# A change to a kernel

A Trainium2 kernel in raw Bass. Each change is traced through the code before it is run; then its result is given, and at the end why.

## The inputs

From the reference program:

~~~python
kernel_name = 'mk_prb_d2_jaxref_r8_318fe0'
~~~

The reference program's inputs, by name, type and shape:

~~~text
L0_attn_x: float32 [8, 256, 128]
L0_attn_gamma: float32 [1, 1, 128]
L0_attn_beta: float32 [1, 1, 128]
L0_attn_w_qkv: float32 [128, 384]
L0_attn_w_out: float32 [128, 128]
L0_attn_b_out: float32 [128]
L0_ffn_norm_scale: float32 [128]
L0_ffn_w_router: float32 [8, 128]
L0_ffn_w_up: float32 [8, 512, 128]
L0_ffn_w_down: float32 [8, 128, 256]
L1_attn_gamma: float32 [128]
L1_attn_w_q: float32 [128, 1024]
L1_attn_w_kv: float32 [128, 2048]
L1_attn_null_kv: float32 [16, 4, 64]
L1_attn_q_scale: float32 [64]
L1_attn_k_scale: float32 [64]
L1_attn_w_out: float32 [1024, 128]
L1_ffn_gate_w: float32 [8, 128]
L1_ffn_w13_weight: float32 [8, 512, 128]
L1_ffn_w2_weight: float32 [8, 128, 256]
~~~

## The kernel

This version passes the check below. Parts that the changes do not touch are left out, as marked.

~~~python
from contextlib import ExitStack
import numpy as np
import concourse.bass as bass
from concourse import mybir
F32 = mybir.dt.float32
F32R = mybir.dt.float32r
U32 = mybir.dt.uint32
ALU = mybir.AluOpType
ACT = mybir.ActivationFunctionType
AX = mybir.AxisListType
P = 128
B, S, D = 8, 256, 128
T = S // P
E = 8
HID = 256
HB = HID // P
# ... lines 17 to 19 left out
HP = H1 // 2
NULL = 2
# ... lines 22 to 24 left out
HALF = 8
STEPS = T * HP
ROUND = STEPS + 5
# ... lines 28 to 41 left out
    def at(self, b, name):
        if isinstance(b, int):
            b = min(b, B - 1)
        return self.sem, b * self.per + (2 * self.per + self.index[name])
def experts_at(p, m0, m1):
    first = range(E) if m0 else []
    second = [8, 10, 12, 14, 16, 17, 18, 19] if m0 else [1, 3, 5, 7, 9, 11, 13, 15]
    out = [(0, p)] if p in first else []
    return out + [(1, second.index(p))] if m1 and p in second else out
def moe_order(before, at):
    out = []
    for e in range(E + 1):
        out += [f"{n}{e - 1}" for n in before if e]
        out += [f"{n}{e}" for n in at if e < E]
    return out
def build(nc, x, w_small, w_up0, w_dn0, w_qkv1, w_out1, w_up1, w_dn1, null_k, null_v, consts, distance, out):
    ctx = ExitStack()
    with ctx:
# ... lines 60 to 65 left out
        def progress(name, names):
            return Progress(sem(name), names)
        small = sb("small", [P, SMALL_COLS])
        cst = sb("cst", [P, CONST_COLS])
        up_h = [sb(f"up_h{i}", [P, E, 2 * HID], F32R) for i in range(2)]
        up_l = [sb(f"up_l{i}", [P, E, 2 * HID], F32R) for i in range(2)]
        down = [sb(f"down{i}", [P, E, HB, D]) for i in range(2)]
        qkv1 = sb("qkv1", [P, 3 * HD1])
        wout1 = sb("wout1", [P, HP, D])
        bias = sb("bias", [P, H1, S])
        nkw = sb("nkw", [NULL * H1, 2, DH1])
        nk_ss = sb("nk_ss", [NULL * H1, 4])
        nkbd = sb("nkbd", [P, HP, 2 * NULL])
        nvbd = sb("nvbd", [NULL * HALF, T, HALF * DH1])
# ... lines 80 to 84 left out
        ident = cols(cst, CONST, "ident")
# ... lines 86 to 94 left out
        x_in = sb("x_in", [P, T, D])
        xn = sb("xn", [P, T, D])
        tin = sb("tin", [P, 2 * T, D])
# ... lines 98 to 101 left out
        start0 = sb("start0", [P, T, D])
        acc0 = sb("acc0", [P, T, D])
        start1 = sb("start1", [P, T, D])
        acc1 = sb("acc1", [P, T, D])
# ... lines 106 to 115 left out
        mix = sb("mix", [P, D])
        rt = [sb(f"rt{i}", [P, T, E]) for i in range(2)]
        prob = sb("prob", [P, T, E])
        gpad = sb("gpad", [P, T, E])
        gtop = sb("gtop", [P, T, E])
        gidx = sb("gidx", [P, T, E], U32)
        gidxf = sb("gidxf", [P, T, 2])
        gmask = sb("gmask", [P, T, 2, GROUPS])
        masked = sb("masked", [P, T, E])
        top = [sb(f"top{i}", [P, T, E]) for i in range(2)]
        topi = [sb(f"topi{i}", [P, T, E], U32) for i in range(2)]
        topf = [sb(f"topf{i}", [P, T, 2]) for i in range(2)]
        tw = [sb(f"tw{i}", [P, 8, T]) for i in range(2)]
        one = [sb(f"one{i}", [P, 2, T, E]) for i in range(2)]
        cw = [sb(f"cw{i}", [P, T, E]) for i in range(2)]
# ... lines 131 to 137 left out
        hid = [sb(f"hid{i}", [P, HB, S]) for i in range(2)]
        sn = sb("sn", [P, T, H1, NULL])
# ... lines 140 to 142 left out
        rl = sb("rl", [P, T, H1])
        prb = [sb(f"prb{i}", [P, 2, S]) for i in range(2)]
        prT = [sb(f"prT{i}", [P, 2, S]) for i in range(3)]
        pnd = sb("pnd", [P, HALF, NULL])
        pn = sb("pn", [P, HALF, NULL])
        pnT = sb("pnT", [NULL * HALF, P])
        o = sb("o", [P, HALF * DH1])
        oT = sb("oT", [P, 4, P])
        raw_up = [qkT[:].rearrange("p a b c -> p (a b c)"), qk[:].rearrange("p a b c -> p (a b c)")]
        dist = prb[0][:, 0]
        nk_sq = prT[0][0:NULL * H1, 0, 0:2 * DH1].rearrange("p (a d) -> p a d", a=2)
        b_gate, b_up, b_y = bank("b_gate"), bank("b_up"), bank("b_y")
        b_sim = [bank("b_simA"), bank("b_simB")]
        b_prT, b_pv, b_front = bank("b_prT"), bank("b_pv"), bank("b_front")
        turn_banks = [b_front, *b_sim]
        small_in, const_in, up0_in, dn0_in = (sem(n) for n in ("small_in", "const_in", "up0_in", "dn0_in"))
        qkv_in, wout_in, up1_in, dn1_in, null_in, dist_in = (sem(n) for n in ("qkv_in", "wout_in", "up1_in", "dn1_in", "null_in", "dist_in"))
# ... lines 160 to 173 left out
        pe_f0 = progress("pe_f0", ["T0", "qk0", "vk0", "ctx", "mix", "out0"])
        act_f0 = progress("act_f0", ["xaT", "xfT", "kexp", "vk", "mix", "topexp", "xfh"])
        pool_f0 = progress("pool_f0", ["rstd0", "rstd1", "xfl"])
        dve_f0 = progress("dve_f0", LN(0) + ["xn0"] + LN(1) + ["msq", "ms", "tin0", "start0", "nkmax", "rksum", "qsT", "ctxT",
                                                               "out0", "rt0"] + TOP(0)
                          + ["gap", "den0", "w1_0", "w2_0", "w1h", "w2h", "one0", "cw0"])
        pe_f1 = progress("pe_f1", ["T1", "logit1"] + PROJ + QKT + VS)
        act_f1 = progress("act_f1", ["xaT1", "xfT1", "rexp0", "rexp1"] + PROJ + QKT + VS + ["xfh1"])
        pool_f1 = progress("pool_f1", ["rstd2", "rstd3", "start1", "sq0", "sq1"]
                           + [f"{n}{i + j}" for i in range(8) for n, j in (("sq", 2), ("rn", 0), ("nrm", 0)) if i + j < 8] + ["xfl1"])
        dve_f1 = progress("dve_f1", LN(2) + ["xn1"] + LN(3) + ["tin1", "rt1", "nrmax", "rsum", "prob", "group",
# ... lines 185 to 191 stand in the diff
            if e:
                return layer, b, e - 1
            return (0, b + 1, E - 1) if layer else (1, b - 2, E - 1)
        def head_order(per_step):
            return [n for p in range(ROUND) for n in per_step(p)]
# ... lines 197 to 205 stand in the diff
        def dve_head_steps(p):
            out = []
# ... lines 208 to 216 stand in the diff
            out += [f"oT{h}" for h in halves_at(p, 7)]
            return out + [f"prT{p - 1}"] * (1 <= p <= STEPS)
        pe_heads = progress("pe_heads", head_order(pe_head_steps))
        dve_heads = progress("dve_heads", head_order(dve_head_steps))
        act_heads = progress("act_heads", head_order(act_head_steps))
# ... lines 222 to 229 stand in the diff
                        front1(b + 1, piece)
                    if piece % 2 == 0:
                        experts(b, p, m0, m1)
        def all_rounds(engine, parts):
            in_round(-1, *parts, m1=False, h=False)
            with engine.Fori(0, B - 2) as b:
                in_round(b, *parts)
            in_round(B - 2, *parts, f0=False)
            in_round(B - 1, *parts, m0=False, f0=False, f1=False)
        block = ctx.enter_context(nc.Block())
        @block.sync
        def _(sp):
# ... lines 242 to 246 left out
            def store(b):
                sp.wait_ge(*dve_heads.at(b, f"add{STEPS // 4 - 1}"))
                sp.wait_ge(*dve_moe[1].at(b, f"y{E - 1}"))
                sp.dma_start(out[b].rearrange("(t p) d -> p t d", p=P), acc1[:]).then_inc(out_stored, 16)
# ... lines 251 to 260 left out
            sp.dma_start(wout1[:].rearrange("p h c -> p (h c)"), w_out1).then_inc(wout_in, 16)
# ... lines 262 to 270 left out
        def _(pool):
# ... lines 272 to 274 left out
            def front0(b, k):
                if k == 0:
                    pool.wait_ge(half_set, 1)
                    pool.wait_ge(*dve_f0.at(b, "var0"))
                    nc.gpsimd.tensor_tensor(rstd[0][:, 0:T], var[0][:, 0:T], halves[:, 0:T], ALU.pow)\
                        .then_inc(*pool_f0("rstd0"))
                if k == 1:
                    pool.wait_ge(*dve_f0.at(b, "ms"))
                    nc.gpsimd.tensor_tensor(rstd[1][:], var[1][:], halves[:, 0:2 * T], ALU.pow)\
# ... lines 284 to 290 stand in the diff
                if k in (17, 18):
                    r = k - 15
                    pool.wait_ge(*dve_f1.at(b, f"var{r}"))
                    nc.gpsimd.tensor_tensor(rstd[r][:, 0:T], var[r][:, 0:T], halves[:, 0:T], ALU.pow)\
                        .then_inc(*pool_f1(f"rstd{r}"))
                if k == 22:
                    pool.wait_ge(*dve_moe[0].at(b, f"y{E - 1}"))
                    pool.wait_ge(*dve_moe[1].at(b - 1, "y0"))
                    pool.wait_ge(*dve_heads.at(b - 1, "add0"))
# ... lines 300 to 310 left out
                if 24 <= k < 32:
                    n = k - 24
                    w, t, g = piece_of(n)
                    hs = slice(g * HALF, (g + 1) * HALF)
                    pool.wait_ge(*dve_f1.at(b, f"floor{n}"))
                    nc.gpsimd.tensor_tensor(rn[:, w, t, hs], ss[:, w, t, hs], halves[:, 0:HALF], ALU.pow).then_inc(*pool_f1(f"rn{n}"))
                    part = qk[:, w, t, g * 512:g * 512 + 512].rearrange("p (h d) -> p h d", h=HALF)
                    pool.wait_ge(*pool_f1.at(b, f"rn{n}"))
                    nc.gpsimd.tensor_tensor(part, part, rn[:, w, t, hs].unsqueeze(2).to_broadcast([P, HALF, DH1]), ALU.mult)\
# ... lines 320 to 326 stand in the diff
                front0(0, k)
            pool.wait_ge(dist_in, 16)
            for h, slope in enumerate(slopes()):
                nc.gpsimd.tensor_scalar(bias[:, h], dist, slope, None, ALU.mult).then_inc(bias_set, 1)
            pool.wait_ge(null_dve, 3)
            nc.gpsimd.tensor_tensor(nk_ss[:, 2:4], nk_ss[:, 0:2], halves[0:NULL * H1, 0:2], ALU.pow).then_inc(null_pool, 1)
            pool.wait_ge(up_hi[1], 1)
# ... lines 334 to 339 left out
        def _(act):
            for prog in (act_f0, act_f1, *act_moe, act_heads):
                act.sem_inc(prog.sem, 2 * prog.per)
            def front0(b, k):
                if k == 4:
# ... lines 345 to 350 left out
                    nc.scalar.activation(xfT[:], b_front[:, S:2 * S], ACT.Copy, scale=rms_scale).then_inc(*act_f0("xfT"))
# ... lines 352 to 355 left out
                if k == 6:
                    act.wait_ge(*pe_f0.at(b, "vk0"))
                    nc.scalar.activation(vk[:].rearrange("p a t d -> p (a t d)"), b_front[:], ACT.Copy).then_inc(*act_f0("vk"))
                if k == 8:
                    act.wait_ge(*pe_f0.at(b, "mix"))
                    nc.scalar.activation(mix[:], b_front[:, 0:D], ACT.Copy).then_inc(*act_f0("mix"))
                if k == 10:
# ... lines 363 to 369 stand in the diff
                if k == 20:
                    act.wait_ge(*pe_f0.at(b + 1, "out0"))
                    act.wait_ge(*pool_f0.at(b + 1, "xfl"))
                    act.wait_ge(*pe_f1.at(b, "T1"))
                    nc.scalar.activation(xaT[:], b_front[:, 0:S], ACT.Copy, scale=gamma1).then_inc(*act_f1("xaT1"))
                    nc.scalar.activation(xfT[:], b_front[:, S:2 * S], ACT.Copy).then_inc(*act_f1("xfT1"))
                if k == 21:
# ... lines 377 to 380 left out
                if 22 <= k < 30:
# ... lines 382 to 385 left out
                    nc.scalar.activation(qk[:, n // 4, n // 2 % 2, n % 2 * 512:n % 2 * 512 + 512], b_front[:], ACT.Copy)\
                        .then_inc(*act_f1(f"proj{n}"))
                if 31 <= k < 39:
# ... lines 389 to 391 left out
                    if n == 0:
                        act.wait_ge(qscale_set, 2)
                        act.wait_ge(*pe_heads.at(b - 1, f"simB{STEPS - 1}"))
                    nc.scalar.activation(qkT[:, w, 4 * g:4 * g + 4, t * P:(t + 1) * P],
                                         turn_banks[n % 3][:].rearrange("p (h q) -> p h q", h=4), ACT.Copy,
                                         **({} if w else {"scale": qscale[:]})).then_inc(*act_f1(f"qkT{n}"))
                if 38 <= k < 42:
                    n = k - 38
                    act.wait_ge(*pe_f1.at(b, f"v{n}"))
                    if n == 0:
                        act.wait_ge(*pe_heads.at(b - 1, f"pv{STEPS - 1}"))
                    nc.scalar.activation(v[:, n // 2, n % 2 * 512:n % 2 * 512 + 512], turn_banks[(8 + n) % 3][:], ACT.Copy)\
# ... lines 404 to 414 stand in the diff
                n = P * (qt + 1)
                if p < STEPS:
                    for i, ab in enumerate("AB"):
                        h = 2 * (p % HP) + i
                        act.wait_ge(*dve_heads.at(b, f"sim{ab}{p}"))
                        nc.scalar.activation(prb[p % 2][:, i, 0:n], prb[p % 2][:, i, 0:n], ACT.Exp, scale=-1.0,
                                             bias=mneg[:, qt, h:h + 1], accum_out=lsum[:, qt, h:h + 1])\
                            .then_inc(*act_heads(f"exp{ab}{p}"))
# ... lines 423 to 433 stand in the diff
                    act.wait_ge(*pe_heads.at(b, f"prT{p1}"))
                    if p1 >= 3:
                        act.wait_ge(*pe_heads.at(b, f"pv{p1 - 3}"))
                    nc.scalar.activation(prT[p1 % 3][:, :, 0:n1], b_prT[:, 0:2 * n1].rearrange("p (a n) -> p a n", a=2),
                                         ACT.Copy).then_inc(*act_heads(f"prT{p1}"))
            for k in range(6):
                front0(0, k)
            act.wait_ge(up0_in, 16)
            nc.scalar.activation(up_h[0][:].rearrange("p e n -> p (e n)"), raw_up[0], ACT.Copy).then_inc(up_hi[0], 1)
# ... lines 443 to 445 left out
            nc.scalar.activation(up_h[1][:].rearrange("p e n -> p (e n)"), raw_up[1], ACT.Copy).then_inc(up_hi[1], 1)
            act.wait_ge(up_lo[0], 1)
            act.wait_ge(up_lo[1], 1)
            all_rounds(act, (scores, values, experts, front0, front1))
        @block.vector
        def _(dve):
            for prog in (dve_f0, dve_f1, *dve_moe, dve_heads):
                dve.sem_inc(prog.sem, 2 * prog.per)
            nc.vector.memset(gpad[:], -1.0).then_inc(pad_set, 1)
            def layer_norm_stats(b, f, r, src, eps=LN_EPS):
# ... lines 456 to 464 left out
                nc.vector.tensor_scalar(var[r][:, 0:T], mv[r][:, :, 1], eps, None, ALU.add).then_inc(*f(f"var{r}"))
# ... lines 466 to 482 left out
            def combine(b, f, i, w):
# ... lines 484 to 489 left out
                nc.vector.tensor_tensor(cw[i][:], one[i][:, 0], one[i][:, 1], ALU.add).then_inc(*f(f"cw{i}"))
            def front0(b, k):
# ... lines 492 to 494 left out
                if k == 1:
# ... lines 496 to 502 left out
                    nc.vector.scalar_tensor_tensor(out=var[1][:, T:2 * T], in0=var[1][:, T:2 * T], scalar=RMS_EPS,
                                                   in1=mv[1][:, :, 1], op0=ALU.add, op1=ALU.add).then_inc(*dve_f0("ms"))
                if k == 3:
# ... lines 506 to 511 left out
                    dve.wait_ge(*dve_moe[0].at(b - 1, "y0"))
                    nc.vector.scalar_tensor_tensor(out=start0[:], in0=xn[:], scalar=2.0, in1=x_in[:], op0=ALU.mult, op1=ALU.add)\
# ... lines 514 to 528 left out
                if k == 10:
                    dve.wait_ge(*dve_f0.at(b, "start0"))
                    dve.wait_ge(*pe_f0.at(b, "out0"))
                    nc.vector.tensor_tensor(start0[:].rearrange("p t d -> p (t d)"), b_front[:, 0:S],
                                            start0[:].rearrange("p t d -> p (t d)"), ALU.add).then_inc(*dve_f0("out0"))
                    nc.vector.tensor_copy(rt[0][:].rearrange("p t e -> p (t e)"), b_front[:, S:S + T * E])\
# ... lines 535 to 541 left out
                if k == 11:
                    dve.wait_ge(*act_f0.at(b, "topexp"))
                    nc.vector.tensor_scalar(tw[0][:, 2], tw[0][:, 1], 1.0, None, ALU.add).then_inc(*dve_f0("den0"))
# ... lines 545 to 551 left out
                if k == 17:
                    dve.wait_ge(*dve_f0.at(b, "w2h"))
                    dve.wait_ge(*dve_moe[0].at(b - 1, f"y{E - 1}"))
                    combine(b, dve_f0, 0, lambda k, t: tw[0][:, 5 + k, t:t + 1])
            def front1(b, k):
                if k == 17:
                    dve.wait_ge(*dve_moe[0].at(b, f"y{E - 1}"))
# ... lines 559 to 568 left out
                if k == 21:
                    dve.wait_ge(*pe_f1.at(b, "logit1"))
                    nc.vector.tensor_copy(rt[1][:].rearrange("p t e -> p (t e)"), b_front[:, 0:T * E]).then_inc(*dve_f1("rt1"))
# ... lines 572 to 597 left out
                if k == 24:
# ... lines 599 to 604 left out
                    nc.vector.tensor_tensor(gmask[:, :, 0], gmask[:, :, 0], gmask[:, :, 1], ALU.add).then_inc(*dve_f1("gmask"))
                    dve.wait_ge(*dve_f1.at(b, "gmask"))
                    for t in range(T):
                        ins = nc.vector.tensor_tensor(masked[:, t].rearrange("p (g e) -> p g e", g=GROUPS),
                                                      prob[:, t].rearrange("p (g e) -> p g e", g=GROUPS),
                                                      gmask[:, t, 0].unsqueeze(2).to_broadcast([P, GROUPS, E // GROUPS]), ALU.mult)
# ... lines 611 to 615 left out
                if k == 26:
                    top2_float(b, dve_f1, 1)
                    nc.vector.tensor_tensor(tw[1][:, 3], top[1][:, :, 0], top[1][:, :, 1], ALU.add).then_inc(*dve_f1("den1"))
# ... lines 619 to 626 left out
                if 23 <= k < 31:
# ... lines 628 to 630 left out
                    nc.vector.tensor_reduce(part, sq[:].rearrange("p (h d) -> p h d", h=8), AX.X, ALU.add).then_inc(*dve_f1(f"ss{n}"))
                    dve.wait_ge(*dve_f1.at(b, f"ss{n}"))
                    nc.vector.tensor_scalar(part, part, 1e-24, None, ALU.max).then_inc(*dve_f1(f"floor{n}"))
                if k == PIECES - 1:
                    dve.wait_ge(*dve_f1.at(b, "tw1"))
                    dve.wait_ge(*dve_moe[1].at(b - 1, f"y{E - 1}"))
                    combine(b, dve_f1, 1, lambda k, t: tw[1][:, 6 + k, t:t + 1])
            def expert(b, layer, e):
                f = dve_moe[layer]
                dve.wait_ge(*act_moe[layer].at(b, f"th{e}"))
# ... lines 641 to 646 stand in the diff
                f, acc, start = dve_moe[layer], (acc0, acc1)[layer], (start0, start1)[layer]
                dve.wait_ge(*pe_moe[layer].at(b, f"dn{e}"))
                if e == 0 and layer == 0:
                    dve.wait_ge(*dve_f0.at(b, "cw0"))
                    dve.wait_ge(*pool_f1.at(b - 1, "start1"))
                if e == 0 and layer == 1:
                    dve.wait_ge(*dve_f1.at(b, "cw1"))
                    dve.wait_ge(*pool_f1.at(b, "start1"))
                    dve.wait_ge(out_stored, b * 16 + 16)
                for t in range(T):
                    begin = e == 0 and not (layer and m0 and t == 0)
                    ins = nc.vector.scalar_tensor_tensor(out=acc[:, t], in0=b_y[:, t * D:(t + 1) * D],
                                                         scalar=cw[layer][:, t, e:e + 1], in1=(start if begin else acc)[:, t],
                                                         op0=ALU.mult, op1=ALU.add)
                ins.then_inc(*f(f"y{e}"))
                dve.wait_ge(*f.at(b, f"y{e}"))
            def experts(b, p, m0, m1):
                for layer, e in experts_at(p - 1, m0, m1):
                    expert_out(b + 1 - layer, layer, e, m0)
                for layer, e in experts_at(p, m0, m1):
                    expert(b + 1 - layer, layer, e)
            def scores(b, p):
                qt = p // HP
                n = P * (qt + 1)
                if p < STEPS:
                    if p % HP == 0:
                        dve.wait_ge(*pe_heads.at(b, f"null{qt}"))
                        nc.vector.tensor_tensor(sn[:, qt].rearrange("p h j -> p (h j)"), b_sim[0][:, 0:NULL * H1], null_bias[:, qt],
                                                ALU.add).then_inc(*dve_heads(f"sn{qt}"))
                        dve.wait_ge(*dve_heads.at(b, f"sn{qt}"))
                        nc.vector.tensor_tensor(nmin[:, qt], sn[:, qt, :, 0], sn[:, qt, :, 1], ALU.min)\
                            .then_inc(*dve_heads(f"nmin{qt}"))
                        dve.wait_ge(*dve_heads.at(b, f"nmin{qt}"))
                    for i, ab in enumerate("AB"):
                        h = 2 * (p % HP) + i
                        if p >= 2:
                            dve.wait_ge(*pe_heads.at(b, f"prT{p - 2}"))
                        dve.wait_ge(*pe_heads.at(b, f"sim{ab}{p}"))
                        dve.sem_inc(dve_met, 1)
                        nc.vector.tensor_tensor_reduce(prb[p % 2][:, i, 0:n], b_sim[i][:, 0:n],
                                                       bias[:, h, S - n:S], 1.0, nmin[:, qt, h:h + 1],
                                                       ALU.add, ALU.min, mneg[:, qt, h:h + 1])\
                            .then_inc(*dve_heads(f"sim{ab}{p}"))
                for half in halves_at(p, 4):
                    q, h0 = half // 2, half % 2 * HALF
                    dve.wait_ge(*dve_heads.at(b, f"simB{4 * half + 3}"))
# ... lines 693 to 700 stand in the diff
                        .then_inc(*dve_heads(f"l1_{half}"))
                    dve.wait_ge(*dve_heads.at(b, f"l1_{half}"))
                    nc.vector.tensor_tensor(rl[:, q, h0:h0 + HALF], rl[:, q, h0:h0 + HALF], lsum[:, q, h0:h0 + HALF], ALU.add)\
# ... lines 704 to 719 stand in the diff
                    dve.wait_ge(*pe_heads.at(b, f"pvn{half}"))
                    nc.vector.tensor_tensor(o[:].rearrange("p (h d) -> p h d", h=HALF),
                                            b_pv[:].rearrange("p (h d) -> p h d", h=HALF),
                                            rl[:, q, h0:h0 + HALF].unsqueeze(2).to_broadcast([P, HALF, DH1]), ALU.mult)\
                        .then_inc(*dve_heads(f"o{half}"))
            for k in range(PIECES):
                front0(0, k)
# ... lines 727 to 736 left out
            nc.vector.tensor_reduce(nk_ss[:, 0:2], nk_sq[:], AX.X, ALU.add).then_inc(null_dve, 1)
# ... lines 738 to 744 left out
            turned = b_pv[:, 0:NULL * H1].rearrange("p (h i j) -> p h i j", i=2, j=NULL)
            nc.vector.tensor_copy(nkbd[0:DH1, :, 0:NULL], turned[0:DH1, :, 0]).then_inc(null_dve, 1)
            nc.vector.tensor_copy(nkbd[DH1:P, :, NULL:2 * NULL], turned[DH1:P, :, 1]).then_inc(null_dve, 1)
            dve.wait_ge(bias_set, H1)
            all_rounds(dve, (scores, values, experts, front0, front1))
        @block.tensor
        def _(pe):
            for prog in (pe_f0, pe_f1, *pe_moe, pe_heads):
                pe.sem_inc(prog.sem, 2 * prog.per)
            def matmul3(ps, w_h, w_l, x_h, x_l, start=True):
                nc.tensor.matmul(ps, w_h, x_h, start=start, stop=False, skip_group_check=True)
                nc.tensor.matmul(ps, w_h, x_l, start=False, stop=False, skip_group_check=True)
                return nc.tensor.matmul(ps, w_l, x_h, start=False, stop=True, skip_group_check=True)
            def turn_inputs(b, f, r):
                pe.wait_ge(const_in, 16)
                pe.wait_ge(*f.at(b, f"tin{r}"))
                for i in range(2 * T):
                    ins = nc.tensor.transpose(b_front[:, i * P:(i + 1) * P], tin[:, i], ident)
                return ins
            def front0(b, k):
# ... lines 765 to 772 left out
                if k == 6:
# ... lines 774 to 776 left out
                    for t in range(T):
                        ins = nc.tensor.transpose(b_front[:, S + t * P:S + (t + 1) * P], keT[:, t * P:(t + 1) * P], ident)
# ... lines 779 to 784 left out
                if k == 8:
                    pe.wait_ge(*dve_f0.at(b, "ctxT"))
                    nc.tensor.matmul(b_front[:, 0:D], ctxT[:], wout0, start=True, stop=True).then_inc(*pe_f0("mix"))
                if k == 9:
                    pe.wait_ge(*act_f0.at(b, "mix"))
                    for t in range(T):
                        nc.tensor.matmul(b_front[:, t * D:(t + 1) * D], qsT[:, t * P:(t + 1) * P], mix[:], start=True, stop=False)
                        nc.tensor.matmul(b_front[:, t * D:(t + 1) * D], ones_row, b_out, start=False, stop=True)
                    for t in range(T):
                        ins = nc.tensor.matmul(b_front[:, S + t * E:S + (t + 1) * E], xfT[:, t * P:(t + 1) * P], router0,
                                               start=True, stop=True)
                    ins.then_inc(*pe_f0("out0"))
            def project(ps, t, c):
                tok = slice(t * P, (t + 1) * P)
                return nc.tensor.matmul(ps[:], xaT[:, tok], qkv1[:, c:c + 512], start=True, stop=True)
            def turn_bank_free(b, m):
                if m >= 3:
                    pe.wait_ge(*act_f1.at(b, f"qkT{m - 3}" if m < 11 else "v0"))
                else:
                    pe.wait_ge(*(dve_heads.at(b - 1, f"sim{'AB'[m - 1]}{STEPS - 1}") if m else act_f1.at(b, "proj7")))
            def front1(b, k):
# ... lines 806 to 808 left out
                if k == 21:
                    pe.wait_ge(*act_f1.at(b, "xfT1"))
                    for t in range(T):
                        ins = nc.tensor.matmul(b_front[:, t * E:(t + 1) * E], xfT[:, t * P:(t + 1) * P], router1, start=True, stop=True)
# ... lines 813 to 819 left out
                if 31 <= k < 39:
# ... lines 821 to 824 left out
                    for i in range(4):
                        hp = 4 * g + i
                        ins = nc.tensor.transpose(turn_banks[n % 3][:, i * P:(i + 1) * P], qk[:, w, t, hp * P:(hp + 1) * P], ident)
                    ins.then_inc(*pe_f1(f"qkT{n}"))
                if 38 <= k < 42:
                    n = k - 38
                    turn_bank_free(b, 8 + n)
# ... lines 832 to 852 stand in the diff
                        ins = nc.tensor.matmul(b_y[:, t * D:(t + 1) * D], hid[e % 2][:, a, t * P:(t + 1) * P], down[layer][:, e, a],
                                               start=(a == 0), stop=(a == HB - 1), skip_group_check=True)
# ... lines 855 to 882 stand in the diff
                        if qt:
                            pe.wait_ge(*dve_heads.at(b, f"simA{p - 1}"))
                        else:
                            pe.wait_ge(*dve_heads.at(b - 1, f"simA{STEPS - 1}"))
                            pe.wait_ge(*act_f1.at(b, "v3"))
                        for i in range(HP):
                            ins = nc.tensor.matmul(b_sim[0][:, 4 * i:4 * i + 4], qkT[:, 0, i, toks], nkbd[:, i], start=True, stop=True,
                                                   skip_group_check=True)
                        ins.then_inc(*pe_heads(f"null{qt}"))
                    for i, ab in enumerate("AB"):
                        ch = slice(i * DH1, (i + 1) * DH1)
                        if p % HP == 0 and i == 0:
                            pe.wait_ge(*dve_heads.at(b, f"sn{qt}"))
                        elif p:
                            pe.wait_ge(*dve_heads.at(b, f"sim{ab}{p - 1}"))
                        else:
# ... lines 899 to 918 stand in the diff
                            ins = nc.tensor.transpose(b_prT[:, (i * nc1 + c) * P:(i * nc1 + c + 1) * P],
                                                      prb[p1 % 2][:, i, c * P:(c + 1) * P], ident)
                    ins.then_inc(*pe_heads(f"prT{p1}"))
                if 3 <= p < STEPS + 3:
                    p3 = p - 3
                    q3 = p3 // HP
                    if p3 % 4 == 0:
                        pe.wait_ge(*(dve_heads.at(b, f"o{p3 // 4 - 1}") if p3 else dve_heads.at(b - 1, f"o{STEPS // 4 - 1}")))
                    if p3 == 0:
                        pe.wait_ge(*act_f1.at(b, "v3"))
                    pe.wait_ge(*act_heads.at(b, f"prT{p3}"))
                    for i in range(2):
                        h = 2 * (p3 % HP) + i
                        for c in range(q3 + 1):
                            ins = nc.tensor.matmul(b_pv[:, h % HALF * DH1:(h % HALF + 1) * DH1], prT[p3 % 3][:, i, c * P:(c + 1) * P],
                                                   v[:, c, h * DH1:(h + 1) * DH1], start=(p3 % 4 == 0 and i == 0 and c == 0),
                                                   stop=False, skip_group_check=True)
                    ins.then_inc(*pe_heads(f"pv{p3}"))
                for half in halves_at(p, 6):
                    pe.wait_ge(*dve_heads.at(b, f"pnT{half}"))
                    nc.tensor.matmul(b_pv[:], pnT[:], nvbd[:, half % 2], start=False, stop=True, skip_group_check=True)\
                        .then_inc(*pe_heads(f"pvn{half}"))
# ... lines 941 to 943 left out
            nc.tensor.transpose(b_pv[:, 0:NULL * H1], nkw[:].rearrange("p a d -> p (a d)"), ident[0:NULL * H1, 0:NULL * H1])\
                .then_inc(null_pe, 1)
            pe.wait_ge(null_dve, 7)
            all_rounds(pe, (scores, values, experts, front0, front1))
def table(widths):
    out, at = {}, 0
# ... lines 950 to 953 left out
SMALL, SMALL_COLS = table([("wq0", P), ("wk0", P), ("wv0", P), ("wout0", D), ("router0", E), ("router1", E), ("b_out", D),
                           ("gamma0", 1), ("beta0", 1), ("rms", 1), ("gamma1", 1), ("qs2", 1), ("ks2", 1)])
CONST, CONST_COLS = table([("ident", P), ("ones", P), ("null_bias", T * NULL * H1), ("head_mask", P), ("iota8", E)])
def constants():
    c = np.zeros((P, CONST_COLS), np.float32)
    def put(name, a):
        at, n = CONST[name]
        c[:, at:at + n] = a
    row = np.arange(P)[:, None]
    put("ident", np.eye(P))
    put("ones", 1.0)
    slope = np.array(slopes(), np.float32)
    gone = np.arange(T)[None, :, None, None] * P + row[:, :, None, None] + NULL - np.arange(NULL)[None, None, None, :]
    put("null_bias", (gone * slope[None, None, :, None]).astype(np.float32).reshape(P, -1))
    put("head_mask", (row // DH0) == (np.arange(P)[None, :] // DH0))
    put("iota8", np.arange(E)[None, :])
# ... lines 970 to 973 left out
def kernel(**inputs):
# ... lines 975 to 980 left out
    parts = {
        "wq0": qkv0[:, 0:P], "wk0": qkv0[:, P:2 * P], "wv0": qkv0[:, 2 * P:3 * P], "wout0": a["L0_attn_w_out"],
        "router0": a["L0_ffn_w_router"].T, "router1": a["L1_ffn_gate_w"].T,
        "b_out": _np.broadcast_to(a["L0_attn_b_out"][None, :], (P, D)),
        "gamma0": a["L0_attn_gamma"].reshape(D, 1), "beta0": a["L0_attn_beta"].reshape(D, 1),
        "rms": a["L0_ffn_norm_scale"].reshape(D, 1), "gamma1": a["L1_attn_gamma"].reshape(D, 1),
# ... lines 987 to 989 left out
    null = a["L1_attn_null_kv"].reshape(H1, NULL, 2, DH1)
    null_k = null[:, :, 0].reshape(H1 * NULL, DH1)
    null_v = _np.zeros((HALF, NULL, T, HALF, DH1), null.dtype)
    for h in range(H1):
        null_v[h % HALF, :, h // HALF, h % HALF] = null[h, :, 1]
    arrays = {
        "x": a["L0_attn_x"],
        "w_small": _np.concatenate([parts[n] for n in SMALL], axis=1),
        "w_up0": a["L0_ffn_w_up"].transpose(2, 0, 1).reshape(D, -1),
        "w_dn0": a["L0_ffn_w_down"].reshape(E, D, HB, P).transpose(3, 0, 2, 1).reshape(P, -1),
        "w_qkv1": _np.concatenate([a["L1_attn_w_q"], a["L1_attn_w_kv"]], axis=1),
        "w_out1": a["L1_attn_w_out"].reshape(HP, P, D).transpose(1, 0, 2).reshape(P, -1),
        "w_up1": a["L1_ffn_w13_weight"].transpose(2, 0, 1).reshape(D, -1),
        "w_dn1": a["L1_ffn_w2_weight"].reshape(E, D, HB, P).transpose(3, 0, 2, 1).reshape(P, -1),
        "null_k": _np.concatenate([null_k, null_k], axis=1),
        "null_v": null_v.reshape(HALF * NULL, -1),
# ... lines 1006 to 1011 left out
    args.append(nc.dram_tensor("result", (B, S, D), _mybir.dt.float32, kind="ExternalOutput").ap())
# ... lines 1013 to 1015 left out
~~~

## The check

Each version is built for the chip and then run in the instruction-level simulator with its race detector on. The run must end, and the outputs must be finite and agree with the reference within bounds. A version can fail by a data race, a semaphore race, a deadlock, NaN or inf, wrong values, a read of memory that it has not written, or a refusal by the build. The simulator fills memory that was never written with NaN and refuses most reads of bytes that still belong to an earlier tile.

## Change 1, to the kernel above

~~~diff
--- before.py
+++ after.py
@@ -185,7 +185,7 @@
                                                                "gmax", "gidx", "gidxf"] + SS(0)
                           + ["gone", "gmask", "masked"] + SS(1) + ["max1", "idx1"] + SS(2)
                           + ["idxf1", "den1", "rden", "rdenh", "tw1"] + [x for n in range(3, 8) for x in SS(n)] + ["one1", "cw1"])
-        pe_moe = [progress(f"pe_moe{i}", moe_order(["dn"], ["gu"])) for i in range(2)]
+        pe_moe = [progress(f"pe_moe{i}", moe_order(["dn"], ["g", "u"])) for i in range(2)]
         act_moe = [progress(f"act_moe{i}", moe_order([], ["th"])) for i in range(2)]
         dve_moe = [progress(f"dve_moe{i}", moe_order(["y"], ["ga", "hid"])) for i in range(2)]
         def expert_before(b, layer, e):
@@ -197,9 +197,10 @@
         def halves_at(p, late):
             return [(p - late) // 4] if p >= late and (p - late) % 4 == 0 and (p - late) // 4 < STEPS // 4 else []
         def pe_head_steps(p):
-            out = [f"pnT{h}" for h in halves_at(p, 5)] + [f"oT{h}" for h in halves_at(p, 7)] + [f"op{h}" for h in halves_at(p, 8)]
+            out = []
             if p < STEPS:
                 out += [f"null{p // HP}"] * (p % HP == 0) + [f"simA{p}", f"simB{p}"]
+            out += [f"pnT{h}" for h in halves_at(p, 5)] + [f"oT{h}" for h in halves_at(p, 7)] + [f"op{h}" for h in halves_at(p, 8)]
             out += [f"prT{p - 1}"] * (1 <= p <= STEPS)
             out += [f"pv{p - 3}"] * (3 <= p < STEPS + 3)
             return out + [f"pvn{h}" for h in halves_at(p, 6)]
@@ -208,9 +209,9 @@
             if p < STEPS:
                 out += [f"sn{p // HP}", f"nmin{p // HP}"] * (p % HP == 0) + [f"simA{p}", f"simB{p}"]
             out += [f"pnd{h}" for h in halves_at(p, 4)]
-            out += [n for h in halves_at(p, 5) for n in (f"pnT{h}", f"l1_{h}", f"l2_{h}", f"rl{h}")]
-            out += [f"add{h}" for h in halves_at(p, 8)]
-            return out + [f"o{h}" for h in halves_at(p, 6)]
+            out += [n for h in halves_at(p, 5) for n in (f"l1_{h}", f"l2_{h}", f"rl{h}")]
+            out += [f"pnT{h}" for h in halves_at(p, 6)]
+            return out + [f"add{h}" for h in halves_at(p, 8)] + [f"o{h}" for h in halves_at(p, 6)]
         def act_head_steps(p):
             out = [f"expA{p}", f"expB{p}"] if p < STEPS else []
             out += [f"pn{h}" for h in halves_at(p, 4)]
@@ -222,8 +223,10 @@
         def in_round(b, scores, values, experts, front0, front1, m0=True, m1=True, f0=True, f1=True, h=True):
             for p in range(ROUND):
                 for piece in (2 * p, 2 * p + 1):
-                    if h:
-                        (values if piece % 2 else scores)(b, p)
+                    if h and piece % 2 == 0:
+                        scores(b, p)
+                    if h and piece % 2:
+                        values(b, p, m0, m1)
                     if f0:
                         front0(b + 2, piece)
                     if f1:
@@ -284,7 +287,7 @@
                         .then_inc(*pool_f0("rstd1"))
                 if k == 16:
                     pool.wait_ge(*act_f0.at(b, "xfh"))
-                    pool.wait_ge(*pe_moe[0].at(b - 1, f"gu{E - 1}"))
+                    pool.wait_ge(*pe_moe[0].at(b - 1, f"u{E - 1}"))
                     nc.gpsimd.tensor_tensor(xf_l[0][:], xfT[:], xf_h[0][:].bitcast(F32), ALU.subtract)\
                         .then_inc(*pool_f0("xfl"))
             def front1(b, k):
@@ -320,7 +323,7 @@
                         .then_inc(*pool_f1(f"nrm{n}"))
                 if k == PIECES - 1:
                     pool.wait_ge(*act_f1.at(b, "xfh1"))
-                    pool.wait_ge(*pe_moe[1].at(b - 1, f"gu{E - 1}"))
+                    pool.wait_ge(*pe_moe[1].at(b - 1, f"u{E - 1}"))
                     nc.gpsimd.tensor_tensor(xf_l[1][:], xfT[:], xf_h[1][:].bitcast(F32), ALU.subtract)\
                         .then_inc(*pool_f1("xfl1"))
             for k in range(PIECES):
@@ -363,7 +366,7 @@
                     act.wait_ge(*dve_f0.at(b, "gap"))
                     nc.scalar.activation(tw[0][:, 1], tw[0][:, 0], ACT.Exp).then_inc(*act_f0("topexp"))
                 if k == 16:
-                    act.wait_ge(*pe_moe[0].at(b - 1, f"gu{E - 1}"))
+                    act.wait_ge(*pe_moe[0].at(b - 1, f"u{E - 1}"))
                     act.wait_ge(*act_f0.at(b, "xfT"))
                     nc.scalar.activation(xf_h[0][:], xfT[:], ACT.Copy).then_inc(*act_f0("xfh"))
             def front1(b, k):
@@ -404,11 +407,16 @@
                         .then_inc(*act_f1(f"v{n}"))
                 if k == PIECES - 1:
                     act.wait_ge(*act_f1.at(b, "xfT1"))
-                    act.wait_ge(*pe_moe[1].at(b - 1, f"gu{E - 1}"))
+                    act.wait_ge(*pe_moe[1].at(b - 1, f"u{E - 1}"))
                     nc.scalar.activation(xf_h[1][:], xfT[:], ACT.Copy).then_inc(*act_f1("xfh1"))
             def experts(b, p, m0, m1):
                 for layer, e in experts_at(p, m0, m1):
-                    act.wait_ge(*pe_moe[layer].at(b + 1 - layer, f"gu{e}"))
+                    act.wait_ge(*pe_moe[layer].at(b + 1 - layer, f"g{e}"))
+                    if e < 2:
+                        l1, b1, e1 = expert_before(b + 1 - layer, layer, 0)
+                        act.wait_ge(*dve_moe[l1].at(b1, f"hid{E - 2 + e}"))
+                    else:
+                        act.wait_ge(*dve_moe[layer].at(b + 1 - layer, f"hid{e - 2}"))
                     nc.scalar.activation(th[e % 2][:], b_gate[:], ACT.Tanh, scale=0.5).then_inc(*act_moe[layer](f"th{e}"))
             def scores(b, p):
                 qt = p // HP
@@ -423,11 +431,11 @@
                 for half in halves_at(p, 4):
                     act.wait_ge(*dve_heads.at(b, f"pnd{half}"))
                     nc.scalar.activation(pn[:], pnd[:], ACT.Exp).then_inc(*act_heads(f"pn{half}"))
+            def values(b, p, m0, m1):
                 for half in halves_at(p, 7):
                     act.wait_ge(*pe_heads.at(b, f"oT{half}"))
-                    nc.scalar.activation(oT[:].rearrange("p a q -> p (a q)"), b_prT[:], ACT.Copy)\
+                    nc.scalar.activation(oT[:].rearrange("p a q -> p (a q)"), b_y[:], ACT.Copy)\
                         .then_inc(*act_heads(f"oT{half}"))
-            def values(b, p):
                 if 1 <= p <= STEPS:
                     p1 = p - 1
                     n1 = P * (p1 // HP + 1)
@@ -641,6 +649,7 @@
                 nc.vector.scalar_tensor_tensor(out=th[e % 2][:], in0=th[e % 2][:], scalar=1.0, in1=b_gate[:],
                                                op0=ALU.add, op1=ALU.mult).then_inc(*f(f"ga{e}"))
                 dve.wait_ge(*f.at(b, f"ga{e}"))
+                dve.wait_ge(*pe_moe[layer].at(b, f"u{e}"))
                 nc.vector.tensor_tensor(hid[e % 2][:].rearrange("p a s -> p (a s)"), b_up[:], th[e % 2][:], ALU.mult)\
                     .then_inc(*f(f"hid{e}"))
             def expert_out(b, layer, e, m0):
@@ -693,8 +702,6 @@
                     nc.vector.tensor_tensor(pnd[:], mneg[:, q, h0:h0 + HALF].unsqueeze(2).to_broadcast([P, HALF, NULL]),
                                             sn[:, q, h0:h0 + HALF], ALU.subtract).then_inc(*dve_heads(f"pnd{half}"))
                 for half in halves_at(p, 5):
-                    dve.wait_ge(*pe_heads.at(b, f"pnT{half}"))
-                    nc.vector.tensor_copy(pnT[:], b_prT[0:NULL * HALF, 0:P]).then_inc(*dve_heads(f"pnT{half}"))
                     q, h0 = half // 2, half % 2 * HALF
                     dve.wait_ge(*act_heads.at(b, f"pn{half}"))
                     nc.vector.tensor_tensor(rl[:, q, h0:h0 + HALF], pn[:, :, 0], pn[:, :, 1], ALU.add)\
@@ -704,16 +711,19 @@
                         .then_inc(*dve_heads(f"l2_{half}"))
                     dve.wait_ge(*dve_heads.at(b, f"l2_{half}"))
                     nc.vector.reciprocal(rl[:, q, h0:h0 + HALF], rl[:, q, h0:h0 + HALF]).then_inc(*dve_heads(f"rl{half}"))
+                for half in halves_at(p, 6):
+                    dve.wait_ge(*pe_heads.at(b, f"pnT{half}"))
+                    nc.vector.tensor_copy(pnT[:], b_y[0:NULL * HALF, 0:P]).then_inc(*dve_heads(f"pnT{half}"))
+            def values(b, p, m0, m1):
                 for half in halves_at(p, 8):
                     dve.wait_ge(*pe_heads.at(b, f"op{half}"))
                     begin = half == 0 and not (isinstance(b, int) and b == B - 1)
                     if begin:
                         dve.wait_ge(*pool_f1.at(b, "start1"))
                         dve.wait_ge(out_stored, b * 16 + 16)
-                    nc.vector.tensor_tensor(acc1[:, half // 2], b_prT[:, 0:D], (start1 if begin else acc1)[:, half // 2], ALU.add)\
+                    nc.vector.tensor_tensor(acc1[:, half // 2], b_y[:, 0:D], (start1 if begin else acc1)[:, half // 2], ALU.add)\
                         .then_inc(*dve_heads(f"add{half}"))
                     dve.wait_ge(*dve_heads.at(b, f"add{half}"))
-            def values(b, p):
                 for half in halves_at(p, 6):
                     q, h0 = half // 2, half % 2 * HALF
                     dve.wait_ge(*dve_heads.at(b, f"rl{half}"))
@@ -832,21 +842,23 @@
                     project(turn_banks[(8 + n) % 3], n // 2, 2 * HD1 + n % 2 * 512).then_inc(*pe_f1(f"v{n}"))
             def expert_up(b, layer, e):
                 l1, b1, e1 = expert_before(b, layer, e)
-                pe.wait_ge(*dve_moe[l1].at(b1, f"hid{e1}"))
                 if e == 0:
                     pe.wait_ge(up_lo[layer], 1)
                     pe.wait_ge(*(pool_f1.at(b, "xfl1") if layer else pool_f0.at(b, "xfl")))
-                for ps, c in ((b_gate, 0 if layer else HID), (b_up, HID if layer else 0)):
+                for name, ps, c, free in (("g", b_gate, 0 if layer else HID, "ga"), ("u", b_up, HID if layer else 0, "hid")):
+                    pe.wait_ge(*dve_moe[l1].at(b1, f"{free}{e1}"))
                     for a in range(HB):
                         cs = slice(c + a * P, c + (a + 1) * P)
                         ins = matmul3(ps[:, a * S:(a + 1) * S], up_h[layer][:, e, cs], up_l[layer][:, e, cs],
                                       xf_h[layer][:], xf_l[layer][:])
-                ins.then_inc(*pe_moe[layer](f"gu{e}"))
-            def expert_down(b, layer, e):
+                    ins.then_inc(*pe_moe[layer](f"{name}{e}"))
+            def expert_down(b, layer, e, p, h):
                 if e == 0:
                     pe.wait_ge((dn0_in, dn1_in)[layer], 16)
                 l1, b1, e1 = expert_before(b, layer, e)
                 pe.wait_ge(*dve_moe[l1].at(b1, f"y{e1}"))
+                if h:
+                    shared_bank_free(b - 1 + layer, p)
                 pe.wait_ge(*dve_moe[layer].at(b, f"hid{e}"))
                 for t in range(T):
                     for a in range(HB):
@@ -855,28 +867,12 @@
                 ins.then_inc(*pe_moe[layer](f"dn{e}"))
             def experts(b, p, m0, m1):
                 for layer, e in experts_at(p - 1, m0, m1):
-                    expert_down(b + 1 - layer, layer, e)
+                    expert_down(b + 1 - layer, layer, e, p, m1)
                 for layer, e in experts_at(p, m0, m1):
                     expert_up(b + 1 - layer, layer, e)
             def scores(b, p):
                 qt = p // HP
                 toks = slice(qt * P, (qt + 1) * P)
-                if p >= 2 and halves_at(p, 5) + halves_at(p, 7) + halves_at(p, 8):
-                    pe.wait_ge(*act_heads.at(b, f"prT{min(p - 2, STEPS - 1)}"))
-                for half in halves_at(p, 5):
-                    pe.wait_ge(*act_heads.at(b, f"pn{half}"))
-                    nc.tensor.transpose(b_prT[0:NULL * HALF, 0:P], pn[:].rearrange("p h j -> p (h j)"), ident).then_inc(*pe_heads(f"pnT{half}"))
-                for half in halves_at(p, 7):
-                    pe.wait_ge(*dve_heads.at(b, f"o{half}"))
-                    for i in range(4):
-                        ins = nc.tensor.transpose(b_prT[:, i * P:(i + 1) * P], o[:, i * P:(i + 1) * P], ident)
-                    ins.then_inc(*pe_heads(f"oT{half}"))
-                for half in halves_at(p, 8):
-                    pe.wait_ge(wout_in, 16)
-                    pe.wait_ge(*act_heads.at(b, f"oT{half}"))
-                    for i in range(4):
-                        ins = nc.tensor.matmul(b_prT[:, 0:D], oT[:, i], wout1[:, half % 2 * 4 + i], start=(i == 0), stop=(i == 3))
-                    ins.then_inc(*pe_heads(f"op{half}"))
                 if p < STEPS:
                     hp = p % HP
                     if p % HP == 0:
@@ -899,20 +895,36 @@
                             pe.wait_ge(*dve_heads.at(b - 1, f"sim{ab}{STEPS - 1}"))
                         nc.tensor.matmul(b_sim[i][:, 0:P * (qt + 1)], qkT[ch, 0, hp, toks], qkT[ch, 1, hp, 0:P * (qt + 1)],
                                          start=True, stop=True).then_inc(*pe_heads(f"sim{ab}{p}"))
-            def values(b, p):
+            def shared_bank_free(b, p):
+                for half in halves_at(p - 1, 5):
+                    pe.wait_ge(*dve_heads.at(b, f"pnT{half}"))
+                for half in halves_at(p - 1, 7):
+                    pe.wait_ge(*act_heads.at(b, f"oT{half}"))
+                for half in halves_at(p - 1, 8):
+                    pe.wait_ge(*dve_heads.at(b, f"add{half}"))
+            def values(b, p, m0, m1):
+                if halves_at(p, 5) + halves_at(p, 7) + halves_at(p, 8):
+                    shared_bank_free(b, p)
+                    for layer, e in experts_at(p - 1, m0, m1):
+                        pe.wait_ge(*dve_moe[layer].at(b + 1 - layer, f"y{e}"))
+                for half in halves_at(p, 5):
+                    pe.wait_ge(*act_heads.at(b, f"pn{half}"))
+                    nc.tensor.transpose(b_y[0:NULL * HALF, 0:P], pn[:].rearrange("p h j -> p (h j)"), ident).then_inc(*pe_heads(f"pnT{half}"))
+                for half in halves_at(p, 7):
+                    pe.wait_ge(*dve_heads.at(b, f"o{half}"))
+                    for i in range(4):
+                        ins = nc.tensor.transpose(b_y[:, i * P:(i + 1) * P], o[:, i * P:(i + 1) * P], ident)
+                    ins.then_inc(*pe_heads(f"oT{half}"))
+                for half in halves_at(p, 8):
+                    pe.wait_ge(wout_in, 16)
+                    pe.wait_ge(*act_heads.at(b, f"oT{half}"))
+                    for i in range(4):
+                        ins = nc.tensor.matmul(b_y[:, 0:D], oT[:, i], wout1[:, half % 2 * 4 + i], start=(i == 0), stop=(i == 3))
+                    ins.then_inc(*pe_heads(f"op{half}"))
                 if 1 <= p <= STEPS:
                     p1 = p - 1
                     nc1 = p1 // HP + 1
-                    if p1:
-                        pe.wait_ge(*act_heads.at(b, f"prT{p1 - 1}"))
-                    else:
-                        pe.wait_ge(*dve_heads.at(b - 1, f"add{STEPS // 4 - 1}"))
-                    for half in halves_at(p, 5):
-                        pe.wait_ge(*dve_heads.at(b, f"pnT{half}"))
-                    for half in halves_at(p, 7):
-                        pe.wait_ge(*act_heads.at(b, f"oT{half}"))
-                    for half in halves_at(p, 8):
-                        pe.wait_ge(*dve_heads.at(b, f"add{half}"))
+                    pe.wait_ge(*(act_heads.at(b, f"prT{p1 - 1}") if p1 else act_heads.at(b - 1, f"prT{STEPS - 1}")))
                     pe.wait_ge(*act_heads.at(b, f"expB{p1}"))
                     for i in range(2):
                         for c in range(nc1):
~~~

### Trace

1. The hunks, in order.
   - `pe_moe` names change from `gu` to `g`, `u`.
   - `pe_head_steps` puts `pnT`, `oT`, `op` after the sims. `dve_head_steps` moves `pnT` to offset 6 and `add` before `o`.
   - `in_round` passes `m0, m1` to `values`.
   - Pool and Activation waits on `gu7` become `u7` (buffers `xf_h`, `xf_l`).
   - Activation `experts` waits `g{e}` plus an older `hid`, then writes `th`.
   - The `oT` copy moves to `values` and reads `b_y`.
   - Vector waits `u{e}` before `hid`. The `pnT` copy and `add` read `b_y`.
   - Tensor `expert_up` has separate waits for `b_gate` and `b_up`.
   - `expert_down` gains `shared_bank_free`.
   - `pnT`, `oT`, `op` write `b_y` instead of `b_prT`, and the waits around `prT` shrink.

2. Sizes. `o` is 512 columns in `HALF * DH1`, which fits 64 per head. `second` reaches p=19, and `null` for `qt` 0 and 1 fits HP=8, so STEPS=16 and ROUND=21; the `H1` line itself is left out. `pnT` falls at p=5,9,13,17, `oT` at 7,11,15,19, `op` at 8,12,16,20, and `o` and `pvn` at 6,10,14,18.

3. Does issue order match the name lists? Tensor at p=8: `null1`, `simA8`, `simB8`, then in `values` `op0`, `prT7`, `pv5`; the list agrees. Vector at p=6: sims, `pnT0`, then `o0`. At p=8: `sn1`, `nmin1`, sims, `pnd1`, then `add0`. At p=5: sims, `l1_0`, `l2_0`, `rl0`. Activation at p=7: exps, then `oT0`, `prT6`. In the expert progress, `dn{e-1}`, `g{e}`, `u{e}` follow `expert_down` then `expert_up`. All agree.

4. Can `g{e}` overwrite `b_gate` too soon? Its readers are `th{e-1}` and `ga{e-1}`. `ga` follows `th`, and the loop waits `ga` for `b_gate` and `hid` for `b_up`. Vector now waits `u{e}` before reading `b_up`. `xf_h` and `xf_l` wait for `u7`, the last matmul using them.

5. Can `th[e % 2]` be overwritten early, now that Tensor runs ahead? For e=2, Activation waits `hid0`. For e=0 and e=1 it waits `hid6` and `hid7` of the preceding expert group. In round -1 and in round B-1 that group is not the true neighbour. There, however, Tensor issued the previous `dn7` after waiting its `hid7`, so `g0` already implies both reads are done. Closed.

6. Deadlock? `expert_down` at p=6 waits Vector `pnT0`, which sits in Vector `scores(6)`, ahead of the wait for that `dn`. At p=8 it waits `oT0` of Activation `values(7)`; Tensor's `oT0` only needs `o0` from Vector `values(6)`. At p=9 it waits `add0` of Vector `values(8)`, whose `op0` was issued at p=8. At p=18 `pnT3` is again in `scores`. No cycle is visible.

7. Is `b_y` free for each down in a normal round (m0 true)? Experts are at 0..7, 8, 10, 12, 14, 16..19, so downs are at 1..9, 11, 13, 15, 17..20. Downs 6, 8, 9, 13, 17, 18 and 20 find the shared user in `halves_at(p - 1, ...)`. Down 11 finds none for `pnT1` of p=9, but `pvn1` at p=10 made Tensor wait `dve_heads` `pnT1`. Down 15 is the same through `pvn2`. Down 1 of the next round follows `op3` at p=20 with no shared wait. It waits its own `hid0`, which Vector issues after waiting on `add3` in program order. Closed.

8. Is `b_y` free of the expert's reader for each shared write in a normal round? The wait is `for layer, e in experts_at(p - 1, m0, m1): ... y{e}`.
   - p=5 waits `y4`; 7, 8, 9, 13, 17, 19 and 20 each have an expert at p-1.
   - p=11 has expert 10.
   - p=12 has none at 11, but `oT` at p=11 already waited for the last down's `y`.
   - p=15 has expert 14, and p=16 follows it in the same way.
   All are closed.

9. Is it still free in the last round? `in_round(B - 1, *parts, m0=False, f0=False, f1=False)` selects `[1, 3, 5, 7, 9, 11, 13, 15]`, so downs are at 2, 4, 6, ..., 16. First shared write: `pnT0` at p=5. `experts_at(4, False, True)` is empty, so the `y` wait is not emitted. `shared_bank_free(7, 5)` looks at p-1=4, where no half falls at offsets 5, 7 or 8; it is empty too.

10. The last user of `b_y` is layer 1, e=1: up at p=3, down at p=4. Its reader is Vector's `scalar_tensor_tensor` with `in0=b_y[:, t * D:(t + 1) * D]`, incrementing `y1` in Vector `experts(4)`. Does any other Tensor wait cover `y1` before `pnT0`?
    - `simA5` and `simB5` wait Vector `simA4` and `simB4`, issued in `scores(4)`, before `experts(4)`.
    - `expert_up` for e=2 at p=5 waits `ga1` and `hid1`, issued in Vector `experts(3)`.
    - `values(4)` waits Activation `prT` and `expB3`, which lead back to Vector sims only.
    - `pnT0` waits `act_heads` `pn0`, which waits `pnd0`, in Vector `scores(4)`.
    - Both front parts are off in this round.
    Nothing reaches `y1`.

11. So Tensor's transpose into `b_y[0:16, 0:128]` is unordered with Vector's read of `b_y[:, 0:128]` for e=1. The Trainium skill's PSUM page says a TensorE write with a VectorE read on one bank and quadrant must be guarded by semaphore, even at other addresses. Here the addresses also overlap. The up matmuls of e=2 in between only add delay, not an order.

12. Remaining shared writes of the last round. `oT0` at p=7 follows down 6; it waits `o0` from Vector `values(6)`, after Vector's own wait on `y2`. `op0` at p=8 waits `y3`. `pnT1` at p=9 is covered by `op0`'s wait. p=11 waits `o1`, after `y4` of p=10. p=12 and p=16 wait `y5` and `y7`; p=13, 15, 17, 19 and 20 follow from those or from `o`. Only p=5 is open, since no `op` precedes it at p=4.

13. Side buffers. The `pnT` SBUF copy at p=10 comes after `o0`, which waited `pvn0`, the reader. `prT` no longer shares `b_prT`, so waiting on the previous `prT` copy is enough.

14. Weighing: name order, deadlock and `th` reuse close. One fault stands: in the last round the `pnT0` transpose at p=5 has no ordering with the `y1` read of `b_y`. The missing edge is static, so the race detector should report it on any schedule. The forecast is a data race on the PSUM bank `b_y`.

Verdict before the run: it fails with a data race (chance of passing: 6 in 100).

### Result

The version failed with a data race.

~~~text
PsumBankConflict: PSUM bank conflict (core 0): PE WRITE(b_y) and the earlier DVE READ(b_y) both use PSUM bank 2, partitions 0-31, and nothing orders them: the earlier instruction is DVE instruction #2026 and engine PE is only synchronized with DVE instructions through #2024.
Prior Instruction I-3471 : DVE TensorScalarPtr out=[dt.float32@acc1_set+128:[[256, 128], [1, 128]]] in=[dt.float32@b_y_set+128:[[512, 128], [1, 128]], dt.float32@cw1_set+9:[[16, 128], [1, 1]], dt.float32@acc1_set+128:[[256, 128], [1, 128]]] op0=AluOpType.mult reverse0=False op1=AluOpType.add reverse1=False apply_transpose=False is_tensor_scalar_addr=False is_scalar_tensor_tensor=True is_tensor_tensor_scan=False negate_second_output=False  update:S[dve_moe1]++1
Current Instruction I-5985 :  PE Matmult wait:S[act_heads]>=518 out=[dt.float32@b_y_set:[[512, 16], [1, 128]]] in=[dt.float32@cst_set:[[456, 128], [1, 128]], dt.float32@pn_set:[[16, 128], [1, 16]]] start_tensor_calc=True stop_tensor_calc=True is_transpose=True tile_size=(128, 32) tile_position=(0, 0)  update:S[pe_heads]++1
~~~

## Trying a fix

Steps 9 to 11 found it. `act_heads>=518` is the wait of `pnT0` for `pn0` in batch 7; `cw1_set+9` marks layer 1, e=1, t=1: `y1`, DVE #2026, beyond #2024. Same bank, though the reported columns differ. The wait must also cover the expert at p-2.

~~~diff
--- before.py
+++ after.py
@@ -906,5 +906,5 @@
                 if halves_at(p, 5) + halves_at(p, 7) + halves_at(p, 8):
                     shared_bank_free(b, p)
-                    for layer, e in experts_at(p - 1, m0, m1):
+                    for layer, e in experts_at(p - 2, m0, m1) + experts_at(p - 1, m0, m1):
                         pe.wait_ge(*dve_moe[layer].at(b + 1 - layer, f"y{e}"))
                 for half in halves_at(p, 5):
~~~

At p=5 of the last round Tensor now waits `y1`, which Vector issues in `experts(4)`, after a `dn1` that Tensor has already issued. The odd steps 7 to 17 gain the same direct wait; in normal rounds the added counts are older. No progress name or count changes and no cycle appears. The remaining risk is a second fault behind this first message, in the reuse of `b_y`, `th` or a left-out part. Chance of passing: 88 in 100.

The patched version passed the check.

The run confirms the missing order at p=5, and that it hid no other fault the check finds; the patched version was not run on a chip. The patch cures the fault with a completion wait on `y1` and takes back no line of the change. It gives up only the unsafe overlap at p=5. The direct waits it adds elsewhere repeat order that other waits already gave, so none of them is shown to be needed.

## Why change 1 failed

The rule that decides is the Trainium skill's, on its page "PSUM — Partial Sum Buffer": guard PSUM by bank and quadrant, not by address. Disjoint columns of `b_y` therefore do not excuse the pair. Before the change `pnT` was written to `b_prT`, a bank that no expert's output used, so no `y` wait was needed there. A chip is exposed too: the same page gives `PSUM_COLLISION`, with wrong read data, if the accesses overlap.

The trace in hindsight. The forecast was right. Steps 9 and 10 decided it: the empty `experts_at(4, False, True)` and the search showing that no wait reaches `y1`.

Three side remarks are wrong, and none touches the verdict. Step 5 names round -1, but no expert group precedes that round. The mismatch is in round 0, where `expert_before` points at layer 1 of batch -1 while the true neighbour is layer 0 of batch 0, and in round B-1. The step's argument through `dn7` and `hid7` holds for those two rounds. Step 6 says that Tensor's `oT0` only needs `o0`; in a normal round it also waits `y6`, which Vector raises in `experts(7)` and which closes no cycle. Step 1 says that `add` is moved before `o` in the name list, but it already stood there.

Step 11 spoke of the t=0 read, `b_y[:, 0:128]`, which overlaps the write; the message names the t=1 read, which that step's bank rule covers equally. The pass of the patched version agrees with steps 6, 7, 8 and 12: no deadlock, and no other unordered use of `b_y` was reported.

To carry over. When a PSUM bank gains a second kind of user, find each other engine's last earlier access for every schedule variant, including the sparse last round, and check that some wait, direct or through other waits, orders the new access after it. A guard that looks back only one step can miss such an access when experts run every second step; it is then safe only where another wait gives the order, as at the odd steps 7 to 17 of the last round.
